# A change to a kernel

A Trainium2 kernel in raw Bass. Each change is traced through the code before it is run; then its result is given, and at the end why.

## The inputs

From the reference program:

~~~python
kernel_name = 'mk_adaln_d1_jaxref_r4_e1a56e'
~~~

The reference program's inputs, by name, type and shape:

~~~text
L0_attn_x: float32 [4, 2048, 256]
L0_attn_w_qkv: float32 [256, 768]
L0_attn_w_proj: float32 [256, 256]
L0_attn_b_proj: float32 [256]
L0_ffn_gate_w: float32 [8, 256]
L0_ffn_w_gate: float32 [8, 256, 352]
L0_ffn_w_up: float32 [8, 256, 352]
L0_ffn_w_down: float32 [8, 352, 256]
L0_ffn_sw_gate: float32 [256, 704]
L0_ffn_sw_up: float32 [256, 704]
L0_ffn_sw_down: float32 [704, 256]
L0_c: float32 [4, 256]
L0_wmod: float32 [256, 1536]
~~~

## The kernel

This version passes the check below. Parts that the changes do not touch are left out, as marked.

~~~python
from collections import namedtuple
from contextlib import ExitStack
import numpy as np
import concourse.bass as bass
from concourse import mybir
F32 = mybir.dt.float32
BF16 = mybir.dt.bfloat16
F32R = mybir.dt.float32r
U32 = mybir.dt.uint32
ALU = mybir.AluOpType
ACT = mybir.ActivationFunctionType
AX = mybir.AxisListType
ds = bass.ds
P = 128
B, S, D = 4, 2048, 256
DC = D // P
H, HD = 16, 16
HALF = HD // 2
ST = 512
TPS = ST // P
SPB = S // ST
# ... lines 22 to 28 left out
MAIN = 3
HEAD_ROWS = ((0, 16, 32, 48, 64, 80), (64, 80, 96, 16, 32, 48))
SHIFT_ROW = (96, 112)
MAX_BASE = (0, 64)
# ... lines 33 to 44 left out
TOPK = 2
NST = B * SPB
# ... lines 47 to 56 left out
def block_kernel(nc, x, w_qkv, w_proj, b_proj, gate_w, w_gate, w_up, w_down, sw_gate, sw_up, sw_down,
# ... lines 58 to 77 left out
    with ExitStack() as whole:
        def keep(name, shape, dt):
            return whole.enter_context(nc.sbuf_tensor(name, shape, dt))
        C = dict(
            ident=keep("ident", [P, P], F32), ident_b=keep("ident_b", [P, P], BF16),
            mod_t=keep("mod_t", [P, len(MOD_CHUNKS), B], F32),
            ga=keep("ga", [P, B, D], F32), gb=keep("gb", [P, 2 * B, D], F32),
# ... lines 85 to 100 left out
def stand_alone(eng, held):
    eng.sem_inc(held, 1)
def setup_stage(nc, C, ident_dram, cond, wmod, gate_w):
    with ExitStack() as ctx:
        def sb(name, shape, dt=F32):
            return ctx.enter_context(nc.sbuf_tensor(name, shape, dt))
        def sem(name):
            return ctx.enter_context(nc.semaphore(name))
# ... lines 109 to 144 left out
        def _(v):
            v.wait_ge(exp_done, 1)
            v.tensor_scalar(c_den[:, :], c_exp[:, :], 1.0, None, ALU.add).then_inc(dve, 1)
# ... lines 148 to 150 left out
            v.tensor_tensor(c_silu[:, :], c_row[:, :], c_inv[:, :], ALU.mult).then_inc(dve, 1)
# ... lines 152 to 156 left out
            v.tensor_copy(c_rep[:, :, :], c_t[:, :, :].rearrange("p c b -> p (c b)").unsqueeze(2)
                          .to_broadcast([P, DC * B, P])).then_inc(c_t_done, 1)
# ... lines 159 to 164 left out
            v.tensor_scalar(sign[:, :, :, :], ps_g[:, :, :, :], 0.0, 2.0, ALU.is_ge, ALU.mult).then_inc(dve, 1)
            v.tensor_scalar(minus[:, :, :, :], ps_g[:, :, :, :], -1.0, None, ALU.mult).then_inc(dve, 1)
# ... lines 167 to 172 left out
                v.scalar_tensor_tensor(C["ga"][:, b, :], sign[:, b, 0, :], -1.0, mag[:, b, 0, :], ALU.add, ALU.mult)
# ... lines 174 to 177 left out
            v.tensor_copy(C["sb"][:, :, :], ps_g[:, :, 0, :])
# ... lines 179 to 203 left out
def qkv_stage(nc, C, x_flat, w_qkv, cos_dram, sin_dram, qk_dram, v_dram):
# ... lines 205 to 222 left out
    with ExitStack() as ctx:
        def sb(name, shape, dt=F32):
            return ctx.enter_context(nc.sbuf_tensor(name, shape, dt))
        def ps(name, shape, dt=F32):
            return ctx.enter_context(nc.psum_tensor(name, shape, dt))
        def sem(name):
            return ctx.enter_context(nc.semaphore(name))
# ... lines 230 to 233 left out
        x_in = sb("x_in", [P, SPB, TPS, D])
# ... lines 235 to 251 left out
        held = sem("p1_held")
        consts = sem("p1_consts")
        x_loaded = [sem(f"p1_x_loaded{i}") for i in range(SPB)]
# ... lines 255 to 258 left out
        pool_own = sem("p1_pool_own")
# ... lines 260 to 277 left out
        def _(sp):
# ... lines 279 to 315 left out
            for slot in range(2):
                sp.wait_ge(qk_stored[slot], 16 * QK_DMAS * (NST // 2 + 1))
                sp.wait_ge(v_stored[slot], 16 * V_DMAS * (NST // 2 + 1))
        @block.gpsimd
        def _(pool):
            pool.memset(v_out[:, :, :, :, :].rearrange("p a t h w -> p (a t h w)"), 0.0).then_inc(pool_own, 1)
            pool.wait_ge(pool_own, 1)
            pool.memset(v_out[:, :, :, :, HD:HD + 1].rearrange("p a t h w -> p (a t h) w"), 1.0).then_inc(const_init, 1)
            pool.memset(power[:, :], -0.5).then_inc(pool_own, 1)
            pool.wait_ge(pool_own, 2)
            pool.sem_inc(sum_done, TPS)
            pool.sem_inc(part3, TPS)
            def rstds(u):
                pool.wait_ge(stat_done, u + 1)
                stand_alone(pool, held)
                pool.tensor_scalar(var[:, :], mv[:, :, 1], EPS, None, ALU.add).then_inc(pool_own, 1)
                pool.wait_ge(pool_own, u + 3)
                pool.tensor_tensor(rstd[:, :], var[:, :], power[:, :], ALU.pow).then_inc(rstd_done, 1)
            def add(u, t):
# ... lines 335 to 337 left out
                pool.tensor_tensor(qk[:, t, :], rot_c[:, t, :], rot_s[:, t, :], ALU.add).then_inc(sum_done, 1)
# ... lines 339 to 353 left out
        def _(v):
            v.sem_inc(x_read, SPB)
            v.sem_inc(rope_done, TPS)
            v.sem_inc(rest_done, 2)
            def stat(u, slot, turn):
                v.wait_ge(x_loaded[slot], turn * 16)
# ... lines 360 to 375 left out
            def rope(u, t, tile):
# ... lines 377 to 384 left out
                v.tensor_tensor(s[:, :, 0:HALF], src[:, :, HALF:HD],
                                sin[:, tile, 0:HALF].unsqueeze(1).to_broadcast([P, G, HALF]), ALU.mult)
                v.tensor_tensor(s[:, :, HALF:HD], src[:, :, 0:HALF],
                                sin[:, tile, HALF:HD].unsqueeze(1).to_broadcast([P, G, HALF]), ALU.mult) \
# ... lines 389 to 395 left out
            def run(b, s, more, tile):
                for t in range(TPS):
                    if tile(t, 0):
                        rope(b * SPB + s, t, s * TPS + t)
                    if t == 0 and more:
                        stat(b * SPB + s + 1, (s + 1) % SPB, b + ((s + 1) // SPB + 1))
# ... lines 402 to 404 left out
                    if t == 1 and more:
                        normalise(b * SPB + s + 1, (s + 1) % 2, (s + 1) % SPB)
# ... lines 407 to 409 left out
        def _(act):
            act.sem_inc(ht_done, 2)
            act.sem_inc(v_done, 2)
            def modulate(u, slot, b):
                for c in range(DC):
                    act.wait_ge(ht_turned, u * DC + (c + 1))
                    stand_alone(act, held)
                    act.activation(h_t[:, slot, c, :], ps_ht[:, c, :], ACT.Identity,
                                   bias=mod_t[:, M_SA + c, ds(b, 1)], scale=mod_t[:, M_CA + c, ds(b, 1)]) \
                        .then_inc(ht_done, 1)
            def take_v(u, t, slot, turn):
                if t == 0:
                    act.wait_ge(v_stored[slot], turn * (16 * V_DMAS))
# ... lines 423 to 425 left out
            def first(u, t, slot, turn):
                if t == 0:
                    act.wait_ge(qk_stored[slot], turn * (16 * QK_DMAS))
# ... lines 429 to 435 left out
            def run(b, s, more, tile):
                for t in range(TPS):
                    if t == 2 and more:
                        modulate(b * SPB + s + 1, (s + 1) % 2, b + (s + 1) // SPB)
                    if tile(t, 0):
                        take_v(b * SPB + s, t, s % 2, b * 2 + (s // 2 + 1))
# ... lines 442 to 449 left out
        def _(pe):
# ... lines 451 to 479 left out
            def run(b, s, more, tile):
                for t in range(TPS):
                    if tile(t, 0):
                        products(b * SPB + s, t, s % 2)
# ... lines 484 to 486 left out
                    if t == 2 and more:
                        turn_h(b * SPB + s + 1, (s + 1) % 2)
            pe.wait_ge(consts, 16 * 3)
            steps_of(run, pe)
def attention_stage(nc, C, qk_dram, v_dram, o_dram):
    MROWS = 2
    NQ = SPB
# ... lines 494 to 523 left out
    def with_late():
        return UNITS[:LATE_END + 1 + LATE_LAG] + [["turn late"]] + UNITS[LATE_END + 1 + LATE_LAG:]
    def work(unit):
        return sum((what.w * what.n if isinstance(what, Piece) else P) + P for what in unit)
    def plan_of(first, maxima):
# ... lines 529 to 535 left out
        out[1].append(["turn rest"])
# ... lines 537 to 539 left out
        if not first:
            out[7].append([("turn o", -1, NQ - 1)])
        for k, u in enumerate(LAST_OF[:-1]):
            out[2 * (u + 2) + 1].append([("turn o", 0, k)])
# ... lines 544 to 566 left out
    with ExitStack() as ctx:
        def sb(name, shape, dt=F32):
            return ctx.enter_context(nc.sbuf_tensor(name, shape, dt))
        def ps(name, shape, dt=F32):
            return ctx.enter_context(nc.psum_tensor(name, shape, dt))
        def sem(name):
            return ctx.enter_context(nc.semaphore(name))
# ... lines 574 to 584 left out
        o_t = sb("o_t", [P, 2, ST])
# ... lines 586 to 590 left out
        held = sem("p2_held")
        init = sem("p2_init")
        blank = sem("p2_blank")
        pool_own = sem("p2_pool_own")
# ... lines 595 to 612 left out
        def _(sp):
            def load_region(g, slot, r):
                cols = slice(r * ST, (r + 1) * ST)
                for stack, side, which in ((k_st, 1, KPART), (q_st, 0, QPART)):
                    for odd in range(2):
                        for row, part in zip(HEAD_ROWS[odd], which):
                            src = qk_dram[ds(g, 1), side, part, :, cols].rearrange("o (a z d) t -> d z (o a) t", d=HD, z=2)
                            sp.dma_start(stack[row:row + HD, slot, odd, :, cols], src[:, odd, :, :]) \
                                .then_inc(qk_in[slot][r], 16)
            def load_v(g, slot):
                for r in range(NQ):
                    sp.dma_start(vs[:, slot, r * TPS:(r + 1) * TPS, :],
                                 v_dram[ds(g * S + r * ST, ST), :].rearrange("(n p) w -> p n w", p=P)) \
# ... lines 626 to 634 left out
            def store_o(g, k):
                sp.wait_ge(o_done, g * NQ + (k + 1 + 2))
                row = g * S + (NQ - 1 - k) * ST
                sp.dma_start(o_dram[ds(row, ST), :].rearrange("(t p) d -> p t d", p=P),
# ... lines 639 to 657 left out
            for slot in range(2):
                if slot == 1:
                    sp.wait_ge(pool_own, 3)
# ... lines 661 to 677 left out
        def _(pool):
            pool.memset(k_st[96:P, 1, :, :, :].rearrange("p z a t -> p (z a t)"), 1.0).then_inc(pool_own, 1)
            for n, stack in enumerate((k_st, q_st)):
                pool.memset(stack[0:HD, 1, 1, :, :].rearrange("p a t -> p (a t)"), 0.0).then_inc(pool_own, 1)
            pool.wait_ge(pool_own, 3)
            pool.memset(mask_qk[:, :, :], 0.0).then_inc(pool_own, 1)
            pool.memset(piece_rest[:, :, :, :].rearrange("p h n k -> p (h n k)"), LOWEST).then_inc(init, 1)
            pool.memset(piece_late[:, :, :, :].rearrange("p h n k -> p (h n k)"), LOWEST).then_inc(init, 1)
            pool.wait_ge(pool_own, 4)
            pool.affine_select(out=mask_qk[:, :, :], in_=mask_qk[:, :, :], compare_op=ALU.is_ge, fill=NEG, base=0,
                               pattern=[[0, HG], [-1, P]], channel_multiplier=1).then_inc(init, 1)
            with pool.Fori(0, GROUPS) as g:
                for u in DIAGONAL:
                    j = POSITIONS[u][1] - TPS * POSITIONS[u][0]
                    for pair in range(2):
                        pool.wait_ge(exp_done, g * STEPS + (2 * u + pair + 1 + 2))
                        stand_alone(pool, held)
# ... lines 695 to 698 left out
        def _(act):
            act.sem_inc(exp_done, 2)
            act.sem_inc(o_copied, 1)
            def copy_o(g, k):
                act.wait_ge(pv_done, g * NPOS + (LAST_OF[k] + 1 + PSLOTS))
                act.wait_ge(o_done, g * NQ + (k + 1))
                act.activation(o_t[:, k % 2, :], ps_o[:, :], ACT.Copy).then_inc(o_copied, 1)
# ... lines 706 to 723 left out
        def _(v):
# ... lines 725 to 750 left out
            def divide(g, k, count, bank, turn):
# ... lines 752 to 755 left out
                v.wait_ge(o_stored[k % 2], turn)
                v.tensor_tensor(o_out[:, k % 2, :, :], flat[:, :, 0:HD],
                                o_inv[:, k % 2, :].unsqueeze(2).to_broadcast([P, TPS * HG, HD]), ALU.mult) \
# ... lines 759 to 761 left out
            def item(what, g, gm, count, bank, stored):
                if what == "turn rest":
                    cut(gm - 1, 1, count, bank, stored[1])
                elif what == "turn late":
                    cut(gm, 0, count, bank, stored[0])
                elif isinstance(what, Piece):
# ... lines 768 to 799 left out
        def _(pe):
# ... lines 801 to 803 left out
            def turn_max(gm, l, bank):
                pe.wait_ge(max_own, gm * 2 + (l + 1))
                stand_alone(pe, held)
                pe.transpose(ps_m[0:COUNT[l][0], bank, 0:P], nmax[l][:, :], ident[:, :]).then_inc(m_done, 1)
            def turn_o(g, k, bank):
                pe.wait_ge(o_copied, g * NQ + (k + 1 + 1))
                for t in range(TPS):
                    last = pe.transpose(ps_m[:, bank, t * P:(t + 1) * P], o_t[:, k % 2, t * P:(t + 1) * P], ident[:, :])
                last.then_inc(m_done, 1)
            def piece(what, bank, slot, turn):
                qi, col, k0, w, h, n = what
                if what in FIRST_OF:
                    pe.wait_ge(qk_in[slot][FIRST_OF[what]], turn * (16 * LOADS))
                for i in range(n):
                    z, a = (h + i) % 2, (h + i) // 2
                    rows = slice(MAX_BASE[z], MAX_BASE[z] + MAIN * HD) if n == 1 else slice(0, SHIFT_ROW[z])
                    last = pe.matmul(ps_m[:, bank, i * w:(i + 1) * w], q_st[rows, slot, z, a, qi * P:(qi + 1) * P],
                                     k_st[rows, slot, z, a, k0:k0 + w], start=(i == 0),
# ... lines 822 to 826 left out
            def item(what, g, gm, bank, slot, turn):
                if what == "turn rest":
                    turn_max(gm - 1, 1, bank)
                elif what == "turn late":
                    turn_max(gm, 0, bank)
                elif isinstance(what, Piece):
                    piece(what, bank, slot, turn)
                else:
                    turn_o(g + what[1], what[2], bank)
            def scores(g, u, slot, pair):
# ... lines 837 to 839 left out
                for hh in range(2):
                    h = 2 * pair + hh
                    rows = SHIFT_ROW[h % 2] + MROWS
                    last = pe.matmul(ps_s[:, pair, hh, j * P:ST],
                                     k_st[0:rows, slot, h % 2, h // 2, kc * P:(kc + 1) * P],
                                     q_st[0:rows, slot, h % 2, h // 2, qt * ST + j * P:(qt + 1) * ST],
# ... lines 846 to 903 left out
def middle_stage(nc, C, o_dram, x_flat, w_proj, b_proj, iota_dram, x1_dram, h2_dram,
                 rows_dram, steps_dram, plan_dram):
    FIRST, LAST = -4, NST
    RSLOTS = 4
    def steps_of(run, engine):
        def within(u):
            return lambda k: 0 <= u + k < NST
        for u in range(FIRST, SPB):
            run(u // SPB, u % SPB, within(u))
        with engine.Fori(1, B - 1) as b:
            for s in range(SPB):
                run(b, s, lambda k: True)
        for u in range((B - 1) * SPB, LAST + 1):
            run(u // SPB, u % SPB, within(u))
    with ExitStack() as ctx:
        def sb(name, shape, dt=F32):
            return ctx.enter_context(nc.sbuf_tensor(name, shape, dt))
        def ps(name, shape, dt=F32):
            return ctx.enter_context(nc.psum_tensor(name, shape, dt))
        def sem(name):
            return ctx.enter_context(nc.semaphore(name))
        ident, ga, gate_t, sb_row, cb_row = (C[k] for k in ("ident", "ga", "gate_t", "sb", "cb"))
        count, plan = C["count"], C["plan"]
        wp = sb("wp", [P, DC, D])
        bp = sb("bp", [P, D])
        bga = sb("bga", [P, B, D])
        iota = sb("iota", [P, TPS, E])
# ... lines 931 to 938 stand in the diff
        var = sb("var3", [P, TPS])
        power = sb("power3", [P, TPS])
        rstd = sb("rstd3", [P, TPS])
        xn = sb("xn3", [P, TPS, D])
        scaled = sb("scaled", [P, TPS, D])
        rows = sb("rows", [P, RSLOTS, TPS, D])
# ... lines 945 to 952 left out
        which = sb("which", [P, TPS, 8], U32)
# ... lines 954 to 957 left out
        hit = sb("hit", [P, TOPK, TPS, E])
# ... lines 959 to 962 left out
        placed = sb("placed", [P, TOPK, TPS, E])
        rank = sb("rank", [P, TOPK, TPS])
        totals = sb("totals", [P, E])
        at_f = sb("at_f", [P, TOPK, TPS])
        at = sb("at", [P, RSLOTS, TOPK * TPS], U32)
# ... lines 968 to 980 left out
        mine = sb("mine", [P, NST * TOPK * TPS, E])
        made_f = sb("made_f", [P, NST * TOPK * TPS])
        zeros = sb("zeros", [P, TPS, D])
        ps_o = ps("ps_o3", [P, DC, ST])
        ps_p = ps("ps_p", [P, TPS, D])
        ps_h = ps("ps_h", [P, DC, ST])
        ps_l = ps("ps_l", [P, TPS, E])
        ps_rank = ps("ps_rank", [P, TPS + 1, E])
        ps_r, ps_all = ps_rank[:, 0:TPS, :], ps_rank[:, TPS, :]
        held = sem("p3_held")
# ... lines 991 to 1000 stand in the diff
        stat_done = sem("p3_stat")
        pool_own = sem("p3_pool_own")
        rstd_done = sem("p3_rstd")
        turned = sem("p3_turned")
        h2_done = sem("p3_h2")
# ... lines 1006 to 1009 left out
        route = sem("p3_route")
        init = sem("p3_init")
        scale_done = sem("p3_scale")
        rows_done = sem("p3_rows")
        chosen_done = sem("p3_chosen")
# ... lines 1015 to 1022 stand in the diff
        zeroed = sem("p3_zeroed")
        step_done = sem("p3_step")
        planned = sem("p3_planned")
        padded = sem("p3_padded")
# ... lines 1027 to 1032 stand in the diff
            sp.dma_start(wp[:, :, :], w_proj.rearrange("(c p) n -> p c n", p=P)).then_inc(consts, 16)
            sp.dma_start(bp[:, :], b_proj.rearrange("(o d) -> o d", o=1).to_broadcast([P, D])).then_inc(consts, 16)
# ... lines 1035 to 1041 stand in the diff
                                 .rearrange("(t p) d -> p t d", p=P)).then_inc(in_done[slot], 16)
                sp.dma_start(x_in[:, slot, :, :], x_flat[ds(u * ST, ST), :].rearrange("(t p) d -> p t d", p=P)) \
                    .then_inc(in_done[slot], 16)
            def run(b, s, has):
                u = b * SPB + s
# ... lines 1047 to 1053 stand in the diff
                    sp.wait_ge(h2_done, u * DC + (2 * DC + 2))
                    sp.dma_start(h2_dram[ds((u + 1) * P, P), :], h2[:, (s + 1) % 2, :, :].rearrange("p c t -> p (c t)")) \
                        .then_inc(h2_stored[(s + 1) % 2], 16)
            for slot in range(2):
                sp.sem_inc(x1_stored[slot], 16)
# ... lines 1059 to 1065 left out
            for e in range(E):
                row = sp.value_load(pad_at[0:1, e:e + 1], min_val=0, max_val=E * REGION - ST)
                sp.dma_start(rows_dram[ds(row, ST), :].rearrange("(t p) d -> p t d", p=P), zeros[:, :, :]) \
                    .then_inc(padded, 16)
            sp.wait_ge(padded, 16 * E)
            for slot in range(2):
                sp.wait_ge(x1_stored[slot], 16 * (NST // 2 + 1))
                sp.wait_ge(h2_stored[slot], 16 * (NST // 2 + 1))
        @block.gpsimd
        def _(pool):
            pool.memset(zeros[:, :, :].rearrange("p t d -> p (t d)"), 0.0).then_inc(zeroed, 1)
# ... lines 1077 to 1128 stand in the diff
            act.sem_inc(h2_done, 2)
            def run(b, s, has):
                u = b * SPB + s
                if has(3):
                    act.wait_ge(ot_read, u + 4)
                    act.wait_ge(o_read, u + 4 + 2)
                    for c in range(DC):
                        act.activation(o_t[:, (s + 1) % 2, c, :], ps_o[:, c, :], ACT.Copy).then_inc(ot_done, 1)
                if has(0):
                    act.wait_ge(lmax_done, u + 1)
                    act.activation(ex[:, :, :], lg[:, :, :], ACT.Exp).then_inc(ex_done, 1)
                if has(1):
                    act.wait_ge(h2_stored[(s + 1) % 2], b * 32 + (16 * ((s + 1) // 2) + 16))
                    for c in range(DC):
                        act.wait_ge(turned, u * DC + (c + 1 + DC))
                        act.activation(h2[:, (s + 1) % 2, c, :], ps_h[:, c, :], ACT.Copy).then_inc(h2_done, 1)
# ... lines 1145 to 1162 stand in the diff
                v.wait_ge(dve_own, u + 1)
                stand_alone(v, held)
                for t in range(TPS):
                    last = v.bn_aggr(mv[:, t, :], stats[:, t, :])
                last.then_inc(stat_done, 1)
            def normalise(u, slot, rslot, b):
                v.wait_ge(rstd_done, u + 1)
                for t in range(TPS):
                    last = v.tensor_scalar(xn[:, t, :], x1[:, slot, t, :], mv[:, t, 0:1], rstd[:, t:t + 1],
                                           ALU.subtract, ALU.mult)
                last.then_inc(x1_read, 1)
                v.wait_ge(x1_read, u + 1 + 2)
# ... lines 1175 to 1181 stand in the diff
                n = [0]
                def step(ins):
                    n[0] += 1
                    ins.then_inc(locate_own, 1)
                    v.wait_ge(locate_own, u * LOCATE + n[0])
                v.wait_ge(ranked, u + 1)
                v.tensor_copy(totals[:, :], ps_all[:, :])
                step(v.tensor_tensor(place[:, :, :], ps_r, count[:, :].unsqueeze(1).to_broadcast([P, TPS, E]), ALU.add))
                for i in range(TOPK):
                    last = v.tensor_tensor(placed[:, i, :, :], hit[:, i, :, :], place[:, :, :], ALU.mult)
                step(last)
                v.tensor_tensor(count[:, :], totals[:, :], count[:, :], ALU.add)
                step(v.tensor_reduce(rank[:, :, :], placed[:, :, :, :], AX.X, ALU.add))
                v.tensor_copy(C["rank"][:, ds(u * TOPK, TOPK), :], rank[:, :, :])
                v.tensor_copy(C["which"][:, ds(u * TOPK, TOPK), :],
                              which_f[:, :, 0:TOPK].rearrange("p t i -> p i t"))
                step(v.scalar_tensor_tensor(at_f[:, :, :], which_f[:, :, 0:TOPK].rearrange("p t i -> p i t"),
                                            float(REGION), rank[:, :, :], ALU.mult, ALU.add))
                assert n[0] == LOCATE
                v.tensor_copy(at[:, rslot, :], at_f[:, :, :].rearrange("p i t -> p (i t)")).then_inc(at_done, 1)
# ... lines 1202 to 1207 left out
            def choose(u):
# ... lines 1209 to 1214 left out
                step(v.tensor_reduce(z[:, :], ex[:, :, :], AX.X, ALU.add))
                step(v.reciprocal(rz[:, :], z[:, :]))
                step(v.tensor_tensor(sc[:, :, :], ex[:, :, :], wide(rz[:, :]), ALU.mult))
                stand_alone(v, held)
# ... lines 1219 to 1221 left out
                stand_alone(v, held)
# ... lines 1223 to 1226 left out
                step(v.tensor_tensor(s2[:, :], best[:, :, 0], best[:, :, 1], ALU.add))
                step(v.tensor_scalar(s2[:, :], s2[:, :], 1e-20, None, ALU.add))
                step(v.reciprocal(r2[:, :], s2[:, :]))
                v.scalar_tensor_tensor(w2[:, :, :], best[:, :, 0:2], ROUTE_SCALE, wide(r2[:, :], 2), ALU.mult, ALU.mult)
                for i in range(TOPK):
                    last = v.tensor_tensor(hit[:, i, :, :], iota[:, :, :], wide(which_f[:, :, i]), ALU.is_equal)
                step(last)
                step(v.tensor_copy(C["weight"][:, ds(u * TPS, TPS), :], w2[:, :, :]))
                v.tensor_tensor(chosen[:, :, :], hit[:, 0, :, :], hit[:, 1, :, :], ALU.add).then_inc(chosen_done, 1)
                assert n[0] == ROUTE
# ... lines 1237 to 1243 stand in the diff
                    locate(u - 1, (s - 1) % RSLOTS)
                if has(0):
                    less_maximum(u)
                if has(1):
                    normalise(u + 1, (s + 1) % 2, (s + 1) % RSLOTS, b + (s + 1) // SPB)
# ... lines 1249 to 1254 stand in the diff
            def step(ins):
                n[0] += 1
                ins.then_inc(step_done, 1)
                v.wait_ge(step_done, n[0])
            def each(a):
                return a.unsqueeze(1).to_broadcast([P, NB, E])
            v.wait_ge(tables_in, 32)
            step(v.tensor_tensor(over[:, :, :], count[:, :].unsqueeze(2).to_broadcast([P, E, MOST]), steps[:, :, :],
                                 ALU.is_gt))
            step(v.tensor_reduce(blocks[:, :], over[:, :, :], AX.X, ALU.add))
            step(v.tensor_copy(ends[:, 0, :], blocks[:, :]))
            for k in range(3):
                by = 1 << k
                v.tensor_copy(ends[:, k + 1, 0:by], ends[:, k, 0:by])
                step(v.tensor_tensor(ends[:, k + 1, by:E], ends[:, k, by:E], ends[:, k, 0:E - by], ALU.add))
            end = ends[:, 3, :]
            step(v.tensor_tensor(start[:, :], end, blocks[:, :], ALU.subtract))
            step(v.tensor_scalar(start_row[:, :], start[:, :], float(ST), None, ALU.mult))
# ... lines 1273 to 1276 left out
            v.tensor_tensor(row_e[:, 0, :, :], row_e[:, 0, :, :], inside[:, :, :], ALU.mult)
            step(v.tensor_tensor(row_e[:, 1, :, :], tables[:, 2, :, :], inside[:, :, :], ALU.mult))
            step(v.tensor_reduce(plan_f[:, :, :], row_e[:, :, :, :], AX.X, ALU.add))
            v.tensor_tensor(pad_f[:, :], tables[:, 1, 0, :], count[:, :], ALU.add)
            step(v.tensor_copy(plan[:, :, :], plan_f[:, :, :]))
            v.tensor_copy(pad_at[:, :], pad_f[:, :]).then_inc(planned, 1)
            every = [P, NST * TOPK * TPS, E]
            flat = "p a t -> p (a t)"
            step(v.tensor_tensor(mine[:, :, :], C["which"][:, :, :].rearrange(flat).unsqueeze(2).to_broadcast(every),
                                 tables[:, 2, 0, :].unsqueeze(1).to_broadcast(every), ALU.is_equal))
            step(v.tensor_tensor(mine[:, :, :], mine[:, :, :], start_row[:, :].unsqueeze(1).to_broadcast(every),
                                 ALU.mult))
            step(v.tensor_reduce(made_f[:, :], mine[:, :, :], AX.X, ALU.add))
            step(v.tensor_tensor(made_f[:, :], made_f[:, :], C["rank"][:, :, :].rearrange(flat), ALU.add))
            v.tensor_copy(C["made_at"][:, :, :].rearrange(flat), made_f[:, :])
        @block.tensor
# ... lines 1293 to 1299 stand in the diff
                    for t in range(TPS):
# ... lines 1301 to 1311 stand in the diff
                pe.wait_ge(h2_done, u * DC + DC)
                for c in range(DC):
                    for t in range(TPS):
                        last = pe.transpose(ps_h[:, c, t * P:(t + 1) * P], rows[:, rslot, t, c * P:(c + 1) * P], ident[:, :])
                    last.then_inc(turned, 1)
# ... lines 1317 to 1328 left out
                        last = pe.matmul(ps_rank[:, t, :], lhs[:, :], chosen[:, tile, :], start=(i == 0),
                                         stop=(i == len(terms) - 1))
                last.then_inc(ranked, 1)
            def run(b, s, has):
                u = b * SPB + s
# ... lines 1334 to 1344 stand in the diff
    full = F // P
    WDMAS = 2 * DC + 2
    with ExitStack() as ctx:
        def sb(name, shape, dt=F32):
            return ctx.enter_context(nc.sbuf_tensor(name, shape, dt))
        def ps(name, shape, dt=F32):
            return ctx.enter_context(nc.psum_tensor(name, shape, dt))
        def sem(name):
            return ctx.enter_context(nc.semaphore(name))
# ... lines 1354 to 1370 left out
        held = sem("p4_held")
        x_in = [sem(f"p4_x_in{i}") for i in range(2)]
# ... lines 1373 to 1391 left out
        def _(sp):
            for slot in range(2):
                sp.sem_inc(made_stored[slot], 16)
            def load(j, slot, reused):
                row = sp.value_load(plan[0:1, 0, ds(j, 1)], min_val=0, max_val=E * REGION - ST)
                e = sp.value_load(plan[0:1, 1, ds(j, 1)], min_val=0, max_val=E - 1)
# ... lines 1398 to 1401 left out
                for c in range(DC):
                    for w, src in ((wg, w_gate), (wu, w_up)):
                        sp.dma_start(w[:, slot, c, 0:F], src[ds(e, 1), c * P:(c + 1) * P, :]
                                     .rearrange("o p f -> (o p) f")).then_inc(w_in[slot], 16)
                sp.dma_start(wd[:, slot, 0:full, :], w_down[ds(e, 1), 0:full * P, :]
                             .rearrange("o (j p) n -> p (o j) n", p=P)).then_inc(w_in[slot], 16)
                sp.dma_start(wd[0:F - full * P, slot, full, :], w_down[ds(e, 1), full * P:F, :]
# ... lines 1409 to 1411 left out
                sp.dma_start(x_r[:, slot, :, :], rows_dram[ds(row, ST), :].rearrange("(t p) d -> p t d", p=P)) \
                    .then_inc(x_in[slot], 16)
            def body(it, slots, loads):
                for slot in slots:
# ... lines 1416 to 1419 left out
                    sp.dma_start(made_dram[ds(j * ST, ST), :].rearrange("(t p) d -> p t d", p=P), made[:, slot, :, :]) \
# ... lines 1421 to 1432 left out
        def _(pool):
# ... lines 1434 to 1440 left out
            def low_weights(j, slot):
                pool.wait_ge(w_high, j * 3 + 2)
                stand_alone(pool, held)
# ... lines 1444 to 1446 left out
                stand_alone(pool, held)
# ... lines 1448 to 1488 left out
        def _(v):
# ... lines 1490 to 1503 left out
            def hidden(j, i, half):
# ... lines 1505 to 1507 left out
                v.tensor_tensor(hid_f[:, half, :], act_g[:, half, :], ps_u[:, half, :], ALU.mult).then_inc(product, 1)
# ... lines 1509 to 1513 left out
            def take_made(j, slot, turn):
                v.wait_ge(down_done, j * NC + 2 * NC)
                v.wait_ge(made_stored[slot], turn * 16 + 16)
# ... lines 1517 to 1535 left out
        def _(pe):
            pe.sem_inc(x_turned, DC)
            pe.sem_inc(down_done, NC)
            def turn(j, slot, turn_no):
                pe.wait_ge(x_in[slot], turn_no * 16)
# ... lines 1541 to 1570 left out
            def body(it, slots, first, last):
                for slot in slots:
                    j = it * 2 + slot
                    for i in range(NC):
# ... lines 1575 to 1579 left out
                        if i == 1 and not last:
                            turn(j + 1, 1 - slot, it + (1 + slot))
            turn(0, 0, 1)
# ... lines 1583 to 1587 left out
def shared_stage(nc, C, h2_dram, x1_dram, made_dram, sw_gate, sw_up, sw_down, out_flat):
# ... lines 1589 to 1591 left out
    PICKS = TOPK * TPS
    with ExitStack() as ctx:
        def sb(name, shape, dt=F32):
            return ctx.enter_context(nc.sbuf_tensor(name, shape, dt))
        def ps(name, shape, dt=F32):
            return ctx.enter_context(nc.psum_tensor(name, shape, dt))
        def sem(name):
            return ctx.enter_context(nc.semaphore(name))
# ... lines 1600 to 1608 left out
        x1 = sb("x1_5", [P, 2, TPS, D])
# ... lines 1610 to 1619 left out
        weight_now = sb("weight_now", [P, 2 * TPS, TOPK])
# ... lines 1621 to 1624 left out
        held = sem("p5_held")
# ... lines 1626 to 1633 left out
        in_done = [sem(f"p5_in{i}") for i in range(2)]
# ... lines 1635 to 1651 left out
        def _(sp):
# ... lines 1653 to 1657 left out
            def load(u, slot):
                sp.wait_ge(h2_done, u + 1)
                sp.wait_ge(out_done, u + 1)
                sp.dma_start(h2[:, slot, :, :].rearrange("p c t -> p (c t)"), h2_dram[ds(u * P, P), :]) \
                    .then_inc(in_done[slot], 16)
                sp.dma_start(x1[:, slot, :, :], x1_dram[ds(u * ST, ST), :].rearrange("(t p) d -> p t d", p=P)) \
                    .then_inc(in_done[slot], 16)
            def body(it, last):
                for slot in range(2):
# ... lines 1667 to 1670 left out
                    sp.dma_start(out_flat[ds(u * ST, ST), :].rearrange("(t p) d -> p t d", p=P), y_out[:, :, :]) \
# ... lines 1672 to 1674 left out
            with sp.Fori(0, NST // 2 - 1) as it:
                body(it, False)
            body(NST // 2 - 1, True)
            sp.wait_ge(stored, 16 * (NST + 1))
        @block.gpsimd
        def _(pool):
# ... lines 1681 to 1686 left out
            def gather(u, slot):
                pool.wait_ge(got_used, u + 1)
                stand_alone(pool, held)
                pool.tensor_copy(at_now[:, slot, :].rearrange("p (i t) -> p i t", i=TOPK),
                                 made_at[:, ds(u * TOPK, TOPK), :]).then_inc(at_copied, 1)
                pool.wait_ge(at_copied, u + 1)
                stand_alone(pool, held)
# ... lines 1694 to 1697 left out
            def body(it, last):
                for slot in range(2):
# ... lines 1700 to 1702 left out
                    pool.wait_ge(in_done[slot], it * 32 + 32)
                    pool.wait_ge(gated_done, u + 1 + 1)
                    pool.wait_ge(stored, u * 16 + 16)
                    pool.tensor_tensor(y_out[:, :, :], gated[:, :, :], x1[:, slot, :, :], ALU.add).then_inc(out_done, 1)
            gather(0, 0)
            with pool.Fori(0, NST // 2 - 1) as it:
                body(it, False)
            body(NST // 2 - 1, True)
        @block.scalar
        def _(act):
            act.sem_inc(silu_done, 2)
            def high_rows(u, slot, turn_no):
                act.wait_ge(in_done[slot], turn_no * 32)
# ... lines 1716 to 1730 left out
            with act.Fori(0, NST // 2 - 1) as it:
                body(it, False)
            body(NST // 2 - 1, True)
        @block.vector
        def _(v):
# ... lines 1736 to 1741 left out
            def mix_experts(u, slot, it):
                v.wait_ge(gathered[slot], it * (16 * PICKS) + 16 * PICKS)
                for t in range(TPS):
                    last = v.tensor_scalar(first[:, t, :], got[:, slot, t, :], weight_now[:, slot * TPS + t, 0:1], None,
                                           ALU.mult)
# ... lines 1747 to 1749 left out
                for t in range(TPS):
                    last = v.scalar_tensor_tensor(mix[:, t, :], got[:, slot, TPS + t, :],
                                                  weight_now[:, slot * TPS + t, 1:2], first[:, t, :], ALU.mult, ALU.add)
                last.then_inc(got_used, 1)
            def hidden(u, i):
# ... lines 1755 to 1757 left out
                v.tensor_tensor(hid_f[:, i % 2, :], act_g[:, i % 2, :], ps_u[:, i % 2, :], ALU.mult).then_inc(product, 1)
# ... lines 1759 to 1768 left out
            def finish(u, slot):
# ... lines 1770 to 1772 left out
                v.tensor_tensor(total[:, :, :], ps_d[:, slot, :, :], mix[:, :, :], ALU.add).then_inc(summed, 1)
                v.wait_ge(summed, u + 3)
                v.wait_ge(out_done, u + 2)
                v.tensor_tensor(gated[:, :, :], total[:, :, :], gb_now[:, :].unsqueeze(1).to_broadcast([P, TPS, D]),
                                ALU.mult).then_inc(gated_done, 1)
            def body(it, first, last):
                for slot in range(2):
                    u = it * 2 + slot
                    for i in range(NC):
# ... lines 1782 to 1784 left out
                        if i == 0 and slot == 0:
                            v.wait_ge(gated_done, it * 2 + 1)
                            v.wait_ge(got_used, it * 2 + 2)
                            v.tensor_copy(weight_now[:, :, :], weight[:, ds(it * (2 * TPS), 2 * TPS), :])
                            v.tensor_copy(gb_now[:, :], gb[:, ds(it, 1), :].rearrange("p o d -> p (o d)")) \
# ... lines 1790 to 1800 left out
            with v.Fori(1, NST // 2 - 1) as it:
                body(it, False, False)
            body(NST // 2 - 1, False, True)
            finish(NST - 1, 1)
        @block.tensor
        def _(pe):
# ... lines 1807 to 1837 left out
            with pe.Fori(1, NST // 2) as it:
                body(it, False)
            down(NST - 1, NC - 1, 1)
_INS = ['L0_attn_x', 'L0_attn_w_qkv', 'L0_attn_w_proj', 'L0_attn_b_proj', 'L0_ffn_gate_w', 'L0_ffn_w_gate',
        'L0_ffn_w_up', 'L0_ffn_w_down', 'L0_ffn_sw_gate', 'L0_ffn_sw_up', 'L0_ffn_sw_down', 'L0_c', 'L0_wmod']
def kernel(**inputs):
# ... lines 1844 to 1853 left out
    args.append(nc.dram_tensor("out_dram", (B, S, D), _mybir.dt.float32, kind="ExternalOutput").ap())
# ... lines 1855 to 1857 left out
~~~

## The check

Each version is built for the chip and then run in the instruction-level simulator with its race detector on. The run must end, and the outputs must be finite and agree with the reference within bounds. A version can fail by a data race, a semaphore race, a deadlock, NaN or inf, wrong values, a read of memory that it has not written, or a refusal by the build. The simulator fills memory that was never written with NaN and refuses most reads of bytes that still belong to an earlier tile.

## Change 1, to the kernel above

~~~diff
--- before.py
+++ after.py
@@ -931,8 +931,8 @@
         o_in = sb("o_in", [P, 2, TPS, D])
         x_in = sb("x_in3", [P, 2, TPS, D])
         o_t = sb("o_t3", [P, 2, DC, ST])
-        y = sb("y", [P, 2, TPS, D])
-        xb = sb("xb", [P, 2, TPS, D])
+        wp_ga = sb("wp_ga", [P, DC, B, D])
+        top_row = sb("top_row", [P, P])
         x1 = sb("x1", [P, 2, TPS, D])
         stats = sb("stats3", [P, TPS, 6])
         mv = sb("mv3", [P, TPS, 2])
@@ -991,10 +991,10 @@
         consts = sem("p3_consts")
         in_done = [sem(f"p3_in{i}") for i in range(2)]
         o_read = sem("p3_o_read")
-        xb_done = sem("p3_xb")
+        folded = sem("p3_folded")
+        biased = sem("p3_biased")
         ot_done = sem("p3_ot")
         ot_read = sem("p3_ot_read")
-        y_done = sem("p3_y")
         x1_done = sem("p3_x1")
         x1_read = sem("p3_x1_read")
         dve_own = sem("p3_dve_own")
@@ -1015,8 +1015,7 @@
         ranked = sem("p3_ranked")
         locate_own = sem("p3_locate_own")
         at_done = sem("p3_at")
-        scattered = sem("p3_scattered")
-        rows_out = sem("p3_rows_out")
+        scattered = [sem(f"p3_scattered{i}") for i in range(RSLOTS)]
         x1_stored = [sem(f"p3_x1_stored{i}") for i in range(2)]
         h2_stored = [sem(f"p3_h2_stored{i}") for i in range(2)]
         tables_in = sem("p3_tables")
@@ -1027,6 +1026,7 @@
         IN_DMAS = 1 + GPB
         ROUTE = 11
         LOCATE = 4
+        SCATTER = 16 * TOPK * TPS
         block = ctx.enter_context(nc.Block())
         @block.sync
         def _(sp):
@@ -1035,7 +1035,7 @@
             sp.dma_start(iota[:, :, :], iota_dram).then_inc(consts, 16)
             def load(u, slot, b, part):
                 sp.wait_ge(o_read, u + 1)
-                sp.wait_ge(xb_done, u + 1)
+                sp.wait_ge(x1_done, u + 1)
                 for hg in range(GPB):
                     sp.dma_start(o_in[:, slot, :, hg * HG * HD:(hg + 1) * HG * HD],
                                  o_dram[ds(b * (GPB * S) + (hg * S + part * ST), ST), :]
@@ -1047,7 +1047,7 @@
                 if has(4):
                     load(u + 4, s % 2, b + 1, s)
                 if has(2):
-                    sp.wait_ge(x1_done, u + 3)
+                    sp.wait_ge(x1_done, u + 3 + 2)
                     sp.dma_start(x1_dram[ds((u + 2) * ST, ST), :].rearrange("(t p) d -> p t d", p=P), x1[:, s % 2, :, :]) \
                         .then_inc(x1_stored[s % 2], 16)
                 if has(1):
@@ -1077,52 +1077,39 @@
             pool.memset(power[:, :], -0.5).then_inc(pool_own, 1)
             pool.wait_ge(pool_own, 1)
             pool.wait_ge(consts, 48)
+            pool.memset(top_row[:, :], 0.0).then_inc(pool_own, 1)
+            pool.wait_ge(pool_own, 2)
+            pool.memset(top_row[0:1, :], 1.0).then_inc(biased, 1)
             for b in range(B):
-                last = pool.tensor_tensor(bga[:, b, :], ga[:, b, :], bp[:, :], ALU.mult)
-            last.then_inc(pool_own, 1)
-            pool.wait_ge(pool_own, 2)
-            pool.sem_inc(xb_done, 2)
-            pool.sem_inc(rows_out, RSLOTS)
+                pool.tensor_tensor(bga[:, b, :], ga[:, b, :], bp[:, :], ALU.mult).then_inc(biased, 1)
+            pool.wait_ge(biased, 1 + B)
             pool.memset(count[:, :], 0.0).then_inc(init, 1)
             pool.memset(ones[:, :], 1.0).then_inc(init, 1)
             pool.memset(strict[:, :], 1.0).then_inc(init, 1)
             pool.wait_ge(init, 3)
             pool.affine_select(out=strict[:, :], in_=strict[:, :], compare_op=ALU.is_ge, fill=0.0, base=-1,
                                pattern=[[1, P]], channel_multiplier=-1).then_inc(init, 1)
-            def scatter(u, rslot):
+            def scatter(u, rslot, turn):
                 pool.wait_ge(at_done, u + 2)
+                if not (isinstance(u, int) and u < 2):
+                    pool.wait_ge(scattered[(rslot + 2) % RSLOTS], turn * SCATTER)
                 stand_alone(pool, held)
                 for j in range(TOPK * TPS):
                     pool.indirect_dma_start(rows_dram, bass.IndirectOffsetOnAxis(at[:, rslot, j:j + 1], 0),
-                                            rows[:, rslot, j % TPS, :], None).then_inc(scattered, 16)
-                pool.wait_ge(scattered, u * (16 * TOPK * TPS) + 16 * TOPK * TPS)
-                pool.sem_inc(rows_out, 1)
+                                            rows[:, rslot, j % TPS, :], None).then_inc(scattered[rslot], 16)
             def run(b, s, has):
                 u = b * SPB + s
-                slot = s % 2
-                turn = b * 2 + (s // 2 + 2)
-                if has(2):
-                    pool.wait_ge(in_done[slot], turn * (16 * IN_DMAS))
-                    stand_alone(pool, held)
-                    pool.tensor_tensor(xb[:, slot, :, :], x_in[:, slot, :, :],
-                                       bga[:, ds(b + (s + 2) // SPB, 1), :].to_broadcast([P, TPS, D]), ALU.add) \
-                        .then_inc(xb_done, 1)
                 if has(1):
                     pool.wait_ge(stat_done, u + 2)
                     stand_alone(pool, held)
                     pool.tensor_scalar(var[:, :], mv[:, :, 1], EPS, None, ALU.add).then_inc(pool_own, 1)
                     pool.wait_ge(pool_own, u + 4)
                     pool.tensor_tensor(rstd[:, :], var[:, :], power[:, :], ALU.pow).then_inc(rstd_done, 1)
-                if has(2):
-                    pool.wait_ge(xb_done, u + 3 + 2)
-                    pool.wait_ge(y_done, u + 3 + 1)
-                    pool.wait_ge(x1_stored[slot], turn * 16)
-                    pool.wait_ge(x1_read, u + 3)
-                    pool.tensor_tensor(x1[:, slot, :, :], y[:, slot, :, :], xb[:, slot, :, :], ALU.add) \
-                        .then_inc(x1_done, 1)
                 if has(-1):
-                    scatter(u - 1, (s - 1) % RSLOTS)
+                    scatter(u - 1, (s - 1) % RSLOTS, b + (s - 3) // SPB + 1)
             steps_of(run, pool)
+            for slot in range(RSLOTS):
+                pool.wait_ge(scattered[slot], SCATTER * (NST // RSLOTS))
         @block.scalar
         def _(act):
             act.sem_inc(ot_done, 2)
@@ -1145,18 +1132,19 @@
             steps_of(run, act)
         @block.vector
         def _(v):
-            v.sem_inc(y_done, 1)
+            v.sem_inc(x1_done, 2)
             v.sem_inc(x1_read, 2)
             v.sem_inc(at_done, 1)
             v.wait_ge(init, 4)
             def wide(a, m=E):
                 return a.unsqueeze(2).to_broadcast([P, TPS, m])
-            def gate_projection(u, slot, b):
+            def residual(u, slot, turn):
                 v.wait_ge(ot_read, u + 1 + 1)
-                v.tensor_tensor(y[:, slot, :, :], ps_p[:, :, :], ga[:, ds(b, 1), :].to_broadcast([P, TPS, D]),
-                                ALU.mult).then_inc(y_done, 1)
+                v.wait_ge(x1_stored[slot], turn * 16)
+                v.wait_ge(x1_read, u + 1)
+                v.tensor_tensor(x1[:, slot, :, :], ps_p[:, :, :], x_in[:, slot, :, :], ALU.add).then_inc(x1_done, 1)
             def statistics(u, slot):
-                v.wait_ge(x1_done, u + 1)
+                v.wait_ge(x1_done, u + 1 + 2)
                 for t in range(TPS):
                     last = v.bn_stats(stats[:, t, :], x1[:, slot, t, :])
                 last.then_inc(dve_own, 1)
@@ -1175,7 +1163,8 @@
                 v.tensor_tensor(scaled[:, :, :], xn[:, :, :], cb_row[:, ds(b, 1), :].to_broadcast([P, TPS, D]),
                                 ALU.mult).then_inc(scale_done, 1)
                 v.wait_ge(scale_done, u + 1)
-                v.wait_ge(rows_out, u + 1)
+                if not (isinstance(u, int) and u < RSLOTS):
+                    v.wait_ge(scattered[rslot], b * SCATTER)
                 v.tensor_tensor(rows[:, rslot, :, :], scaled[:, :, :], sb_row[:, ds(b, 1), :].to_broadcast([P, TPS, D]),
                                 ALU.add).then_inc(rows_done, 1)
             def locate(u, rslot):
@@ -1237,7 +1226,7 @@
             def run(b, s, has):
                 u = b * SPB + s
                 if has(2):
-                    gate_projection(u + 2, s % 2, b + (s + 2) // SPB)
+                    residual(u + 2, s % 2, b * 2 + (s // 2 + 2))
                 if has(1):
                     statistics(u + 1, (s + 1) % 2)
                 if has(-1):
@@ -1249,6 +1238,9 @@
                 if has(0):
                     choose(u)
             v.wait_ge(consts, 48)
+            for b in range(B):
+                v.tensor_tensor(wp_ga[:, :, b, :], wp[:, :, :], ga[:, b, :].unsqueeze(1).to_broadcast([P, DC, D]),
+                                ALU.mult).then_inc(folded, 1)
             steps_of(run, v)
             v.wait_ge(at_done, NST + 1)
             n = [0]
@@ -1293,7 +1285,7 @@
         def _(pe):
             pe.sem_inc(o_read, 2)
             pe.sem_inc(ot_read, 1)
-            def front(u, slot, turn):
+            def front(u, slot, turn, b):
                 pe.wait_ge(in_done[slot], turn * (16 * IN_DMAS))
                 pe.wait_ge(ot_done, u * DC + DC)
                 for c in range(DC):
@@ -1301,11 +1293,13 @@
                         last = pe.transpose(ps_o[:, c, t * P:(t + 1) * P], o_in[:, slot, t, c * P:(c + 1) * P], ident[:, :])
                 last.then_inc(o_read, 1)
                 pe.wait_ge(ot_done, u * DC + (DC + 2))
-                pe.wait_ge(y_done, u + 1)
+                pe.wait_ge(x1_done, u + 2)
                 for t in range(TPS):
                     for c in range(DC):
-                        last = pe.matmul(ps_p[:, t, :], o_t[:, slot, c, t * P:(t + 1) * P], wp[:, c, :],
-                                         start=(c == 0), stop=(c == DC - 1))
+                        pe.matmul(ps_p[:, t, :], o_t[:, slot, c, t * P:(t + 1) * P],
+                                  wp_ga[:, c, ds(b, 1), :].rearrange("p o d -> p (o d)"), start=(c == 0), stop=False)
+                    last = pe.matmul(ps_p[:, t, :], top_row[:, :], bga[:, ds(b, 1), :].rearrange("p o d -> p (o d)"),
+                                     start=False, stop=True)
                 last.then_inc(ot_read, 1)
             def back(u, slot, rslot):
                 pe.wait_ge(rows_done, u + 1)
@@ -1334,11 +1328,13 @@
                 if has(-1):
                     ranks(u - 1)
                 if has(3):
-                    front(u + 3, (s + 1) % 2, b * 2 + ((s + 3) // 2 + 1))
+                    front(u + 3, (s + 1) % 2, b * 2 + ((s + 3) // 2 + 1), b + (s + 3) // SPB)
                 if has(1):
                     back(u + 1, (s + 1) % 2, (s + 1) % RSLOTS)
             pe.wait_ge(consts, 48)
             pe.wait_ge(init, 4)
+            pe.wait_ge(biased, 1 + B)
+            pe.wait_ge(folded, B)
             steps_of(run, pe)
 def expert_stage(nc, C, rows_dram, made_dram, w_gate, w_up, w_down):
     NC = -(-F // P)
~~~

### Trace

1. Hunks in order.
   - Buffers: `y`, `xb` go; `wp_ga` [P, DC, B, D] and `top_row` [P, P] come.
   - Semaphores: `xb_done`, `y_done`, `rows_out` go; `folded`, `biased` come; `scattered` becomes four, one per row slot.
   - `SCATTER = 16 * TOPK * TPS` = 128.
   - SP: `load` waits `x1_done`; the x1 store waits two higher.
   - Pool: fills `top_row`, `bga`; loses the xb and x1 adds; `scatter` waits for a scatter two units back; final waits added.
   - Vector: `gate_projection` becomes `residual`; `normalise` waits `scattered[rslot]`; a prologue makes `wp_ga`.
   - PE: `front` uses `wp_ga` and a third matmul with `top_row` and `bga`; waits for `biased`, `folded`.

2. Space. Removed: 2 x 2·4·256·4 = 16384 bytes per partition. Added: 2·4·256·4 = 8192 and 512. The total shrinks. Semaphores change by +2+3-3 = +2 in this stage.

3. Pool prologue. `power` memset gives `pool_own` 1, `top_row` zeros give 2, the wait for 2 precedes `pool.memset(top_row[0:1, :], 1.0)`, so the overlapping memsets are ordered. That row and the four `bga` products raise `biased` to 5 = 1 + B. Is the later count `pool.wait_ge(pool_own, u + 4)` still right? First trip with has(1) is u = -1: 2 plus one tensor_scalar = 3 = u + 4. It closes. `bp` is read after `consts` 48.

4. Prologue for PE. `wp_ga[:, :, b, :]` is written by Vector after `consts` 48, four increments of `folded`; PE waits for `folded` B and `biased` 1 + B before `front`. Vector first waits `init` 4, which Pool raises after its own `biased` wait, and Pool depends only on `consts`. No cycle. Every element of `wp_ga`, `top_row` and `bga` is written before the first read. All operands start at partition 0, so no quadrant mismatch arises for Vector's two SBUF inputs.

5. Arithmetic. Old: (o·wp)·ga + x + ga·bp. New: o·(wp·ga) by column, plus `top_row`.T @ `bga`, which is row 0 of `bga` given to all 128 tokens, plus x. `ga` was multiplied by token-partition data and so is replicated across partitions; using it on the contraction partitions of `wp` therefore scales columns correctly. Everything named is fp32, so only rounding differs. A routing near-tie could flip, but rounding at fp32 level makes that improbable.

6. Accumulation. `ps_p` is 4·256·4 = 4096 bytes, two banks, so t = 0, 1 share one. Sequence for t: c = 0 with start, c = 1, then the bias with stop. The Trainium skill's PSUM page says a first matmul clears written bits over the bank but not data, and two groups open at once would lose a sum. Here group t ends before t + 1 starts, as MATMULs complete in program order. Each output is 256 columns, within a bank. It closes.

7. `x1_done`, preset 2 by Vector, is 2 + (U + 1) after residual(U).
   - SP load(U): x_in slot last read by residual(U-2), count U + 1; the wait is `u + 1`. Matches.
   - SP store of u + 2: u + 5; the wait is `u + 3 + 2`. Matches.
   - statistics(U): U + 3. Matches.
   - PE front(U): ps_p last read by residual(U-1), count U + 2; the wait is `u + 2`. U = 0 passes on the preset. Matches.

8. residual(U) reads `x_in` without waiting `in_done`. Is the DMA ordered? `front` waits `in_done[slot], turn * (16 * IN_DMAS)`, a count that includes the x load, before the matmuls whose last raises `ot_read`; residual waits `ot_read` U + 2 = preset 1 plus U + 1. Ordered through PE. For U = 0 (u = -3, b = -1, s = 1) turn = -2 + 2 + 1 = 1. The next load of the slot needs `x1_done`, so the in_done increments cannot overlap.

9. Overwriting `x1`. `x1_stored[slot], turn * 16`: u = -2 gives b = -1, s = 2, turn = -2 + 3 = 1, the preset; U = 2 gives 2; u = 3 (U = 5) gives 0 + 1 + 2 = 3 = 5//2 + 1. `x1_read, u + 1` for U is 2 + (U - 1), i.e. normalise(U-2) done, and bn_stats of U-2 was followed by the `dve_own` wait. PSUM enters as one tensor input only, which the skill allows on VectorE.

10. `scattered`. Scatter U adds 8·16 = 128 to slot U%4.
   - Pool turn for U = u - 1 is b + (s-3)//4 + 1; the unit waited for is u - 3, number (u-3)//4 + 1. u = 3: U = 2, turn 1, slot (2+2)%4 = 0, unit 0. Middle u = 6: b = 1, s = 2, turn 1 + (-1) + 1 = 1, unit 3 in slot 3 = (1+2)%4. Last u = 16: turn 4 - 1 + 1 = 4, unit 13 in slot 1. All agree; U < 2 is skipped.
   - normalise(U): b is U//4; U = 4 comes at static u = 3 and waits 128 on slot 0; U = 15 waits 384 on slot 3. U < 4 is skipped and its slots are fresh.
   - The end waits are 128·4 = 512 per slot.
   Could a later scatter fill the count early? Scatter(U) follows `at_done` of U, after normalise(U); scatter(U+2) follows Pool's own wait. No mixing, and each wait asks for the full 8·16, which the DMA page requires.

11. `at` reuse: locate(U) writes slot U%4 after normalise(U) in Vector's program, which waited for scatter(U-4). Closed. Two scatters may now be in flight to `rows_dram`; routed rows are distinct, and eight unordered scatters already formed one unit. Pad DMAs against the last scatters: SP lines 1059 to 1065 are left out and unchanged, yet `rows_out` was deleted, so they cannot have used it; the targets start past each expert's count.

12. Deadlock. Vector step u: residual(u+2) needs front(u+2), PE step u-1, whose `x1_done` u + 4 comes from residual(u+1) at Vector step u-1, its first action. Load(u+2) at SP step u-2 needs residual(u), Vector step u-2, itself needing front(u) from an earlier load. normalise(u+1) needs scatter(u-3), Pool step u-2, which needs locate(u-3) in Vector step u-2, placed before normalise there. Pool no longer blocks rstd behind the latest scatter. No cycle.

13. Register operands `ds(b, 1)` on PE: front's b is b + (s+3)//SPB, so u = 13 - 1 = 12 gives unit 15, b = 3; u = 1 gives 1. In range. The flattening `p o d -> p (o d)` leaves 256 contiguous elements.

14. Nothing found fails. The riskiest new access is Vector's read of `x_in` without its own DMA wait, closed by PE's `in_done` wait followed by `ot_read`. Residual doubt lies in the unordered scatters and unseen lines. The forecast is a pass.

Verdict before the run: it passes the check (chance of passing: 86 in 100).

### Result

The version passed the check. It also gave the right result on a Trainium2 chip.

## Why change 1 passed

A near version failed with a semaphore race:

~~~text
SemaphoreRace: Pool (I-14201) waits for semaphore $195 p3_scattered >= 128, which can be met by Pool (I-14141) (incremented it to 16), Pool (I-14144) (incremented it to 32), Pool (I-14147) (incremented it to 48), Pool (I-14150) (incremented it to 64), Pool (I-14153) (incremented it to 80), Pool (I-14156) (incremented it to 96), Pool (I-14159) (incremented it to 112), Pool (I-14162) (incremented it to 128) and also by Pool (I-14172) (incremented it to 144), Pool (I-14175) (incremented it to 160), Pool (I-14178) (incremented it to 176), Pool (I-14181) (incremented it to 192), Pool (I-14184) (incremented it to 208), Pool (I-14187) (incremented it to 224), Pool (I-14190) (incremented it to 240), [cut]
~~~

From that version to this one:

~~~diff
--- before.py
+++ after.py
@@ -1016,5 +1016,5 @@
         locate_own = sem("p3_locate_own")
         at_done = sem("p3_at")
-        scattered = sem("p3_scattered")
+        scattered = [sem(f"p3_scattered{i}") for i in range(RSLOTS)]
         x1_stored = [sem(f"p3_x1_stored{i}") for i in range(2)]
         h2_stored = [sem(f"p3_h2_stored{i}") for i in range(2)]
@@ -1090,12 +1090,12 @@
             pool.affine_select(out=strict[:, :], in_=strict[:, :], compare_op=ALU.is_ge, fill=0.0, base=-1,
                                pattern=[[1, P]], channel_multiplier=-1).then_inc(init, 1)
-            def scatter(u, rslot):
+            def scatter(u, rslot, turn):
                 pool.wait_ge(at_done, u + 2)
                 if not (isinstance(u, int) and u < 2):
-                    pool.wait_ge(scattered, u * SCATTER - SCATTER)
+                    pool.wait_ge(scattered[(rslot + 2) % RSLOTS], turn * SCATTER)
                 stand_alone(pool, held)
                 for j in range(TOPK * TPS):
                     pool.indirect_dma_start(rows_dram, bass.IndirectOffsetOnAxis(at[:, rslot, j:j + 1], 0),
-                                            rows[:, rslot, j % TPS, :], None).then_inc(scattered, 16)
+                                            rows[:, rslot, j % TPS, :], None).then_inc(scattered[rslot], 16)
             def run(b, s, has):
                 u = b * SPB + s
@@ -1107,7 +1107,8 @@
                     pool.tensor_tensor(rstd[:, :], var[:, :], power[:, :], ALU.pow).then_inc(rstd_done, 1)
                 if has(-1):
-                    scatter(u - 1, (s - 1) % RSLOTS)
+                    scatter(u - 1, (s - 1) % RSLOTS, b + (s - 3) // SPB + 1)
             steps_of(run, pool)
-            pool.wait_ge(scattered, SCATTER * NST)
+            for slot in range(RSLOTS):
+                pool.wait_ge(scattered[slot], SCATTER * (NST // RSLOTS))
         @block.scalar
         def _(act):
@@ -1164,5 +1165,5 @@
                 v.wait_ge(scale_done, u + 1)
                 if not (isinstance(u, int) and u < RSLOTS):
-                    v.wait_ge(scattered, u * SCATTER - (RSLOTS - 1) * SCATTER)
+                    v.wait_ge(scattered[rslot], b * SCATTER)
                 v.tensor_tensor(rows[:, rslot, :, :], scaled[:, :, :], sb_row[:, ds(b, 1), :].to_broadcast([P, TPS, D]),
                                 ALU.add).then_inc(rows_done, 1)
~~~

The riskiest spot is the scatter pipeline. Before the change, Pool waited for each unit's eight DMAs before issuing the next, so one `scattered` semaphore never counted two units at once. The change lets scatter(U) start once scatter(U-2) has landed, so two units can be in flight.

The near version kept one semaphore. Its only Pool wait for 128 is `pool.wait_ge(scattered, u * SCATTER - SCATTER)` at U = 2. Scatter(0) has eight increments, to 128. Scatter(1), already issued, raises the same semaphore to 144 and on. The message lists both sets for that one wait, so 128 did not prove scatter(0) landed. The Trainium skill's DMA page gives the rule: one semaphore per in-flight slot.

Here `.then_inc(scattered[rslot], 16)` counts each row slot apart. At U = 2 Pool waits for slot 0 at 128, and only scatter(0) has raised it. Scatter(4), the next on that slot, follows this wait in Pool's program. It also follows `at_done` for unit 4, hence Vector's `v.wait_ge(scattered[rslot], b * SCATTER)`. Neither wait can be met by another unit's increments.

The new `x1_done` counts, the moved `x1_stored` wait and the unchanged `ot_read` count also match their producers.

The trace in hindsight. The forecast was right. Step 10 decided it: it recounted turns (unit 0 at 128, unit 13 at turn 4, end waits 512) and asked whether a later scatter could fill a count early, the very fault of the near version. Step 14 ranked the `x_in` read as riskiest, while the near run failed in the scatters. Step 11 on the pad DMAs rested on left-out lines and on inferring where the targets start; step 5 inferred that `ga` is replicated over partitions and guessed that routing ties would not flip. The pass shows that none of these broke the check on its inputs, and the chip run agreed.

To carry over. When a change lets a second batch of DMAs start before the first has landed, check that each increment of a wait's semaphore that the wait does not count is ordered after the wait, or after the increments that the wait counts.
